# GNN kernel: reordered table-building prologue (constants, PE/ACT pipeline), reworked node-update chain and renumbered waits, edges fed in their given order, wider bound for the unclamped softplus

A Trainium2 kernel in raw Bass, reviewed for correctness before it was run.

## The reference

~~~python
import numpy as np
import jax
import jax.numpy as jnp
def _softmax(x, axis=-1):
    return jax.nn.softmax(x, axis=axis)
def _gelu(x):
    return jax.nn.gelu(x, approximate=True)
def _silu(x):
    return jax.nn.silu(x)
def _sigmoid(x):
    return jax.nn.sigmoid(x)
def _layernorm(x, axis=-1, eps=1e-05):
    m = jnp.mean(x, axis=axis, keepdims=True)
    v = jnp.var(x, axis=axis, keepdims=True)
    return (x - m) / jnp.sqrt(v + eps)
def _scatter_add(tgt, idx, src, axis=0):
    return tgt.at[idx].add(src)
def _segment_sum(src, seg, n):
    return jax.ops.segment_sum(src, seg, n)
kernel_name = 'mk_gnn_preln_d2_gnn_r32_430687'
def setup_inputs(seed: int=0):
    np.random.seed(seed)
    _w = jnp.asarray
    def _rec_inputs():
        import jax
        import jax.numpy as jnp
        _gk = jax.random.key(seed)
        x = -0.0005121 + 1.001 * jax.random.normal(jax.random.fold_in(_gk, 1), (3125, 64), jnp.float32)
        _s = jax.random.randint(jax.random.fold_in(_gk, 2), (50000,), 0, 3125, jnp.int32)
        _d = jax.random.randint(jax.random.fold_in(_gk, 3), (50000,), 0, 3125, jnp.int32)
        _loop = jnp.arange(3125, dtype=jnp.int32)
        src = jnp.concatenate([_s, _d, _loop])
        dst = jnp.concatenate([_d, _s, _loop])
        _o = jnp.argsort(dst, stable=True)
        src = src[_o]
        dst = dst[_o]
        edge_attr_64 = -9.77346e-05 + 0.999888 * jax.random.normal(jax.random.fold_in(_gk, 12), (103125, 64), jnp.float32)
        edge_weight = jax.random.uniform(jax.random.fold_in(_gk, 14), (103125,), jnp.float32, 0.0, 0.999998)
        return (x, src, dst, edge_attr_64, edge_weight)
    x, src, dst, edge_attr_64, edge_weight = _rec_inputs()
    def _L0_gnn_setup():
        import jax, jax.numpy as jnp
        import numpy as np
        N_NODES = 50000
        N_EDGES = 25000
        ATOM_F = 64
        NBR_F = 64
        EPS = 1e-05
        def batch_norm(x, gamma, beta):
            mu = x.mean(axis=0)
            var = x.var(axis=0)
            return gamma * (x - mu) * jax.lax.rsqrt(var + EPS) + beta
        key = jax.random.key(seed)
        ks = jax.random.split(key, 8)
        d_in = 2 * ATOM_F + NBR_F
        d_out = 2 * ATOM_F
        return {'atom_in_fea': jax.random.normal(ks[0], (N_NODES, ATOM_F), dtype=jnp.float32), 'nbr_fea': jax.random.normal(ks[1], (N_EDGES, NBR_F), dtype=jnp.float32), 'edge_src': jax.random.randint(ks[2], (N_EDGES,), 0, N_NODES), 'edge_dst': jax.random.randint(ks[3], (N_EDGES,), 0, N_NODES), 'W_full': jax.random.normal(ks[4], (d_in, d_out), dtype=jnp.float32) / np.sqrt(d_in), 'b_full': jnp.zeros((d_out,), dtype=jnp.float32), 'bn1_g': jnp.ones((d_out,), dtype=jnp.float32), 'bn1_b': jnp.zeros((d_out,), dtype=jnp.float32), 'bn2_g': jnp.ones((ATOM_F,), dtype=jnp.float32), 'bn2_b': jnp.zeros((ATOM_F,), dtype=jnp.float32)}
    _L0_gnn_all = _L0_gnn_setup()
    _L0_gnn_in = {k: v for k, v in _L0_gnn_all.items() if k in ('W_full', 'b_full', 'bn1_g', 'bn1_b', 'bn2_g', 'bn2_b')}
    del _L0_gnn_all
    def _L1_gnn_setup():
        import jax, jax.numpy as jnp
        import numpy as np
        N, E, DIN, DOUT = (50000, 25000, 64, 64)
        key = jax.random.key(seed)
        k1, k2, k3, k4, k5 = jax.random.split(key, 5)
        x = jax.random.normal(k1, (N, DIN), dtype=jnp.float32)
        edge_index = jax.random.randint(k2, (2, E), 0, N, dtype=jnp.int64)
        edge_attr = jax.random.uniform(k3, (E,), dtype=jnp.float32)
        W = jax.random.normal(k4, (DIN, DOUT), dtype=jnp.float32) / np.sqrt(DIN)
        b = jax.random.normal(k5, (DOUT,), dtype=jnp.float32) * 0.01
        return {'x': x, 'edge_index': edge_index, 'edge_attr': edge_attr, 'return_attention_weights': 0, 'W': W, 'b': b}
    _L1_gnn_all = _L1_gnn_setup()
    _L1_gnn_in = {k: v for k, v in _L1_gnn_all.items() if k in ('W', 'b')}
    del _L1_gnn_all
    return {'x': x, 'src': src, 'dst': dst, 'edge_attr_64': edge_attr_64, 'edge_weight': edge_weight, 'L0_gnn_W_full': _L0_gnn_in['W_full'], 'L0_gnn_b_full': _L0_gnn_in['b_full'], 'L0_gnn_bn1_g': _L0_gnn_in['bn1_g'], 'L0_gnn_bn1_b': _L0_gnn_in['bn1_b'], 'L0_gnn_bn2_g': _L0_gnn_in['bn2_g'], 'L0_gnn_bn2_b': _L0_gnn_in['bn2_b'], 'L1_gnn_W': _L1_gnn_in['W'], 'L1_gnn_b': _L1_gnn_in['b']}
def reference(x, src, dst, edge_attr_64, edge_weight, L0_gnn_W_full, L0_gnn_b_full, L0_gnn_bn1_g, L0_gnn_bn1_b, L0_gnn_bn2_g, L0_gnn_bn2_b, L1_gnn_W, L1_gnn_b):
    import jax
    import jax.numpy as jnp
    def _L0_gnn_ref(atom_in_fea, nbr_fea, edge_src, edge_dst, W_full, b_full, bn1_g, bn1_b, bn2_g, bn2_b):
        import jax, jax.numpy as jnp
        import numpy as np
        N_NODES = 50000
        N_EDGES = 25000
        ATOM_F = 64
        NBR_F = 64
        EPS = 1e-05
        def batch_norm(x, gamma, beta):
            mu = x.mean(axis=0)
            var = x.var(axis=0)
            return gamma * (x - mu) * jax.lax.rsqrt(var + EPS) + beta
        atom_src = atom_in_fea[edge_src]
        atom_dst = atom_in_fea[edge_dst]
        total = jnp.concatenate([atom_src, atom_dst, nbr_fea], axis=1)
        total = batch_norm(total @ W_full + b_full, bn1_g, bn1_b)
        filter_fea, core_fea = jnp.split(total, 2, axis=1)
        nbr_msg = jax.nn.sigmoid(filter_fea) * jax.nn.softplus(core_fea)
        atom_update = jax.ops.segment_sum(nbr_msg, edge_dst, num_segments=atom_in_fea.shape[0])
        return jax.nn.softplus(atom_in_fea + batch_norm(atom_update, bn2_g, bn2_b))
    def _L1_gnn_ref(x, edge_index, edge_attr, return_attention_weights, W, b):
        import jax, jax.numpy as jnp
        import numpy as np
        N, E, DIN, DOUT = (50000, 25000, 64, 64)
        n = x.shape[0]
        src, dst = (edge_index[0], edge_index[1])
        deg = jax.ops.segment_sum(jnp.ones_like(src, dtype=x.dtype), dst, num_segments=n)
        dis = jnp.where(deg > 0, jax.lax.rsqrt(jnp.maximum(deg, 1)), jnp.zeros_like(deg))
        norm = dis[src] * dis[dst]
        h = x @ W
        msg = h[src] * norm[:, None]
        out = jax.ops.segment_sum(msg, dst, num_segments=n) + b
        return out
    edge_index = jnp.stack([src, dst])
    h = jnp.maximum(_layernorm(x, axis=-1), 0.0)
    x = x + _L0_gnn_ref(h, edge_attr_64, src, dst, L0_gnn_W_full, L0_gnn_b_full, L0_gnn_bn1_g, L0_gnn_bn1_b, L0_gnn_bn2_g, L0_gnn_bn2_b)
    h = jnp.maximum(_layernorm(x, axis=-1), 0.0)
    x = x + _L1_gnn_ref(h, edge_index, edge_weight, 0, L1_gnn_W, L1_gnn_b)
    return x
_drawn_inputs = setup_inputs
def setup_inputs(seed=0):
    import zlib
    import numpy as np
    out = dict(_drawn_inputs(seed))
    spreads = {'L0_gnn_b_full': (0.0, 0.8),
     'L0_gnn_bn1_g': (1.0, 0.2),
     'L0_gnn_bn1_b': (0.0, 0.8),
     'L0_gnn_bn2_g': (1.0, 0.2),
     'L0_gnn_bn2_b': (0.0, 0.1)}
    factors = {'L1_gnn_b': 8.0}
    for name, (base, spread) in spreads.items():
        noise = np.random.default_rng([zlib.crc32(name.encode()), seed]).standard_normal(out[name].shape)
        drawn = base * np.exp(spread * noise) if base else spread * noise
        out[name] = jnp.asarray(drawn.astype(out[name].dtype))
    for name, factor in factors.items():
        out[name] = (out[name] * factor).astype(out[name].dtype)
    return out
~~~

## The kernel before

This version passed the check below.

Parts that the change does not touch are left out, as marked.

~~~python
import numpy as np
import concourse.bass as bass
from concourse import mybir
from contextlib import ExitStack
from functools import partial
P = 128
SLOTS = 8
GROUP = P * SLOTS
HALF = GROUP // 2
WIN = 64
WINB = 64
WINH = 32
EPS = 1e-5
CAP = 40.0
def build_gnn(nc, x, src, dst, edge_attr, w_full, b_full, bn1_g, bn1_b, bn2_g, bn2_b, w1, b1, out):
    fp32, i32, bf16, i16, u8 = (mybir.dt.float32, mybir.dt.int32, mybir.dt.bfloat16, mybir.dt.int16, mybir.dt.uint8)
    ALU, ACT, AX = mybir.AluOpType, mybir.ActivationFunctionType, mybir.AxisListType
    N, F = x.shape
    E = src.shape[0]
    D = 2 * F
    NG = -(-E // GROUP)
    NFULL = E // GROUP
    TAIL = E - NFULL * GROUP
    PAIRS = NFULL // 2
    assert NFULL % 2 == 0 and 0 < TAIL and NG == NFULL + 1 and NG <= P
    NT = 25
    NP = N // NT
    assert NP * NT == N and NP <= P
    NW, NWB = -(-N // WIN), -(-N // WINB)
# ... lines 30 to 32 left out
    HI = -(-N // P)
    SHIFT = (P // WINH).bit_length() - 1
# ... lines 35 to 79 left out
    TAIL_LOADS = sum((full > 0) + (rest > 0) for _, full, rest in tail_halves)
    h_tab = nc.dram_tensor("h_tab", (N, F), fp32).ap()
    b_tab = nc.dram_tensor("b_tab", (N + WINB, D), fp32).ap()
    total_d = nc.dram_tensor("total_d", (D, NG * GROUP), fp32).ap()
    affine_d = nc.dram_tensor("affine_d", (D, 3), fp32).ap()
    g_tab = nc.dram_tensor("g_tab", (N, F), fp32).ap()
    ctx = ExitStack()
    with ctx:
        def sb(name, shape, dt=fp32, scope=None):
            return (scope or ctx).enter_context(nc.sbuf_tensor(name, shape, dt))
        def psum(name, shape, scope):
            return scope.enter_context(nc.psum_tensor(name, shape, fp32))
        def sem(name):
            return ctx.enter_context(nc.semaphore(name))
        X = sb("X", [NP, NT, F])
        H = sb("H", [NP, NT, F])
# ... lines 96 to 111 left out
        def settle(eng):
            eng.sem_inc(passed, 1)
        def when_fits(eng, emit, flag=fits_i):
            fits = eng.value_load(flag[0:1, 0:1], min_val=0, max_val=1)
            with eng.If(fits == 1):
# ... lines 117 to 119 left out
        with ExitStack() as st:
# ... lines 121 to 124 left out
            HT = sb("HT", [F + 1, NT, NP], fp32, st)
# ... lines 126 to 128 left out
            spread = sb("spread", [NG, 4, P], fp32, st)
            ends = sb("ends", [P, 2, 2 * NG], fp32, st)
            gaps = sb("gaps", [P, 3, 2 * NG], fp32, st)
            part = sb("part", [P, 1], fp32, st)
            flag = sb("flag", [P, 4], fp32, st)
            ps_t = [psum(f"ps_t{i}", [F, 4, NP], st) for i in range(2)]
            ps_b = [psum(f"ps_b{i}", [NP, 4, D], st) for i in range(2)]
            ps_g = psum("ps_g", [P, 4, NG], st)
            x_in, d_in, w_in = sem("x_in"), sem("d_in"), sem("w_in")
            consts, dve, act_ln, act_ht = sem("consts"), sem("dve"), sem("act_ln"), sem("act_ht")
            h_ready, ht_ps, b_ps, b_sb = sem("h_ready"), sem("ht_ps"), sem("b_ps"), sem("b_sb")
            spread_ready, spread_ps, tabs_out = sem("spread_ready"), sem("spread_ps"), sem("tabs_out")
            zero_ready, ones_ready = sem("zero_ready"), sem("ones_ready")
            fills = [(at, min(tail_halves[1][0], GROUP - at)) for at in range(TAIL, GROUP, tail_halves[1][0])]
            chunks = [(c, min(4, NT - 4 * c)) for c in range(-(-NT // 4))]
            with nc.Block() as block:
                @block.sync
                def _(sp):
                    sp.dma_start(X[:, :, :], x.rearrange("(p t) f -> p t f", t=NT)).then_inc(x_in, 16)
                    sp.dma_start(d_rows[0:NFULL, :], dst[0:NFULL * GROUP].rearrange("(g e) -> g e", e=GROUP)).then_inc(d_in, 16)
                    sp.dma_start(d_rows[NFULL:NG, 0:TAIL], dst[NFULL * GROUP:E].rearrange("(g e) -> g e", g=1)).then_inc(d_in, 16)
                    for at, n in fills:
                        sp.dma_start(d_rows[NFULL:NG, at:at + n], dst[E - n:E].rearrange("(g e) -> g e", g=1)).then_inc(d_in, 16)
                    sp.dma_start(w_dst[0:F, :], w_full[F:2 * F, :]).then_inc(w_in, 16)
                    sp.dma_start(w_dst[F:F + 1, :], b_full.rearrange("(a f) -> a f", a=1)).then_inc(w_in, 16)
                    sp.dma_start(w_edge[0:F, :], w_full[0:F, :]).then_inc(w_in, 16)
                    sp.dma_start(w_edge[F:D, :], w_full[2 * F:3 * F, :]).then_inc(w_in, 16)
                    sp.wait_ge(zero_ready, 1)
                    sp.dma_start(b_tab[N:N + WINB, :], zero_rows[:, :]).then_inc(tabs_out, 16)
                    sp.wait_ge(h_ready, 1)
                    sp.dma_start(h_tab.rearrange("(p t) f -> p t f", t=NT), H[:, :, :]).then_inc(tabs_out, 16)
                    sp.wait_ge(b_sb, len(chunks))
                    sp.dma_start(b_tab[0:N, :].rearrange("(p t) f -> p t f", t=NT), Brows[:, :, :]).then_inc(tabs_out, 16)
                    sp.wait_ge(tabs_out, 48)
                @block.gpsimd
                def _(pool):
                    nc.gpsimd.memset(zero_rows[:, :], 0.0).then_inc(zero_ready, 1)
                    nc.gpsimd.memset(ident[:, :], 0.0).then_inc(consts, 1)
                    nc.gpsimd.iota(part[:, :], pattern=[[0, 1]], base=0, channel_multiplier=1,
                                   allow_small_or_imprecise_dtypes=True).then_inc(consts, 1)
                    nc.gpsimd.iota(iota_w[:, :], pattern=[[1, WIN]], base=0, channel_multiplier=0,
                                   allow_small_or_imprecise_dtypes=True).then_inc(consts, 1)
                    nc.gpsimd.iota(win_p[:, :], pattern=[[WINB, NWB]], base=0, channel_multiplier=1,
                                   allow_small_or_imprecise_dtypes=True).then_inc(consts, 1)
                    nc.gpsimd.iota(win_c[:, :], pattern=[[WIN, NW]], base=0, channel_multiplier=0,
                                   allow_small_or_imprecise_dtypes=True).then_inc(consts, 1)
                    nc.gpsimd.memset(count[:, :, :].bitcast(i32), 0).then_inc(consts, 1)
                    nc.gpsimd.memset(agg[:, :], 0.0).then_inc(consts, 1)
                    pool.wait_ge(consts, 7)
                    nc.gpsimd.affine_select(out=ident[:, :], in_=ident[:, :], compare_op=ALU.not_equal, fill=1.0,
                                            base=0, pattern=[[-1, P]], channel_multiplier=1).then_inc(consts, 1)
                @block.vector
                def _(v):
                    done = [0]
                    def step(ins):
                        done[0] += 1
                        ins.then_inc(dve, 1)
                        v.wait_ge(dve, done[0])
                    def per_node(k):
                        return row[:, k, :].unsqueeze(2).to_broadcast([NP, NT, F])
                    nc.vector.memset(HT[F:F + 1, :, :], 1.0).then_inc(ones_ready, 1)
                    v.wait_ge(x_in, 16)
                    step(nc.vector.reduce_sum(row[:, 0, :], X[:, :, :], axis=AX.X))
# ... lines 192 to 197 left out
                    step(nc.vector.reciprocal(row[:, 3, :], row[:, 1, :]))
                    step(nc.vector.tensor_tensor(sq[:, :, :], H[:, :, :], per_node(3), ALU.mult))
                    nc.vector.tensor_scalar(H[:, :, :], sq[:, :, :], 0.0, None, ALU.max).then_inc(h_ready, 1)
                    v.wait_ge(d_in, 16 * (2 + len(fills)))
                    halves = d_rows[:, :].rearrange("g (h e) -> g h e", h=2)
                    nc.vector.tensor_reduce(lo_hi[:, 0, :], halves, axis=AX.X, op=ALU.min)
                    step(nc.vector.tensor_reduce(lo_hi[:, 1, :], halves, axis=AX.X, op=ALU.max))
                    nc.vector.tensor_copy(spread[:, :, :], lo_hi[:, :, :].rearrange("g k h -> g (k h)").unsqueeze(2).to_broadcast([NG, 4, P])).then_inc(spread_ready, 1)
                    v.wait_ge(spread_ps, 1)
                    v.wait_ge(consts, 8)
                    for k in range(2):
                        last = nc.vector.tensor_copy(ends[:, k, :].rearrange("p (g h) -> p h g", h=2), ps_g[:, 2 * k:2 * k + 2, :])
                    step(last)
                    nc.vector.tensor_copy(base_bc[:, :, :], ends[:, 0, :].rearrange("p (g h) -> p g h", h=2))
                    nc.vector.tensor_scalar(base_p[:, :], ends[:, 0, :].rearrange("p (g h) -> p g h", h=2)[:, :, 0], part[:, 0:1], None, ALU.add)
                    nc.vector.tensor_copy(base_i[:, :], ends[0:1, 0, :])
                    step(nc.vector.memset(gaps[:, :, :], 0.0))
                    nc.vector.tensor_tensor(gaps[:, 0, :], ends[:, 1, :], ends[:, 0, :], ALU.subtract)
                    nc.vector.tensor_tensor(gaps[:, 1, 0:NG], ends[:, 1, :].rearrange("p (g h) -> p g h", h=2)[:, :, 1],
# ... lines 217 to 220 left out
                        last = nc.vector.tensor_scalar(flag[:, k:k + 1], flag[:, k:k + 1], float(limit), None, ALU.is_lt)
                    step(last)
                    step(nc.vector.tensor_tensor(flag[:, 0:1], flag[:, 0:1], flag[:, 1:2], ALU.mult))
                    step(nc.vector.tensor_tensor(flag[:, 1:2], flag[:, 0:1], flag[:, 2:3], ALU.mult))
                    step(nc.vector.tensor_copy(fits_i[:, :], flag[0:1, 1:2]))
                @block.scalar
                def _(a):
                    a.wait_ge(dve, 6)
                    nc.scalar.activation(row[:, 1, :], row[:, 2, :], ACT.Sqrt).then_inc(act_ln, 1)
                    for c, k in chunks:
                        a.wait_ge(ht_ps, c + 1)
                        nc.scalar.activation(HT[0:F, 4 * c:4 * c + k, :], ps_t[c % 2][:, 0:k, :], ACT.Copy).then_inc(act_ht, 1)
                        a.wait_ge(b_ps, c + 1)
                        nc.scalar.activation(Brows[:, 4 * c:4 * c + k, :], ps_b[c % 2][:, 0:k, :], ACT.Copy).then_inc(b_sb, 1)
                @block.tensor
                def _(pe):
                    pe.wait_ge(consts, 8)
                    pe.wait_ge(ones_ready, 1)
                    pe.wait_ge(w_in, 64)
                    pe.wait_ge(h_ready, 1)
                    for c, k in chunks:
                        if c >= 2:
                            pe.wait_ge(act_ht, c - 1)
                        for t in range(k):
                            last = nc.tensor.transpose(ps_t[c % 2][:, t, :], H[:, 4 * c + t, :], ident[0:NP, 0:NP])
                        last.then_inc(ht_ps, 1)
                        pe.wait_ge(act_ht, c + 1)
                        if c >= 2:
                            pe.wait_ge(b_sb, c - 1)
                        for t in range(k):
                            last = nc.tensor.matmul(ps_b[c % 2][:, t, :], HT[:, 4 * c + t, :], w_dst[:, :],
                                                    start=True, stop=True)
                        last.then_inc(b_ps, 1)
                    pe.wait_ge(spread_ready, 1)
                    for k in range(4):
                        last = nc.tensor.matmul(ps_g[:, k, :], spread[:, k, :], ident[0:NG, 0:NG], start=True, stop=True)
                    last.then_inc(spread_ps, 1)
        with ExitStack() as st:
            idx = sb("idx", [P, 2, SLOTS], i32, st)
            Z = sb("Z", [P, 2, SLOTS, D], fp32, st)
            ZT = sb("ZT", [D, 2, HALF], fp32, st)
            d_row = sb("d_row", [WINB, 2, GROUP], i32, st)
            hot_t = sb("hot_t", [WINB, 2, GROUP], fp32, st)
            B_win = sb("B_win", [WINB, 2, D], fp32, st)
            tot = sb("tot", [D, 2, GROUP], fp32, st)
            ps_z = [psum(f"ps_z{h}", [D, HALF], st) for h in range(2)]
# ... lines 267 to 273 left out
            HSPLIT = [(0, (HI + 1) // 2), ((HI + 1) // 2, HI)]
# ... lines 275 to 287 left out
            LEAD = 4
# ... lines 289 to 295 left out
            with nc.Block() as block:
                @block.sync
                def _(sp):
                    def stage(general):
                        def group(i, u, g, tail):
# ... lines 301 to 317 left out
                            settle(sp)
                            sp.dma_start(d_row[:, u, 0:d_cols], dst[ds(e0, d_cols)].unsqueeze(0).to_broadcast([WINB, d_cols])).then_inc(drow_in[u], 16)
                            if general:
                                with sp.Fori(0, NWB) as r:
                                    sp.wait_ge(win_used, g * NWB + r + 1)
                                    settle(sp)
                                    sp.dma_start(B_win[:, 0, :], b_tab[ds(r * WINB, WINB), :]).then_inc(bwin_in[0], 16)
                            else:
                                first = sp.value_load(base_i[0:1, ds(g * 2, 1)], min_val=0, max_val=N - 1)
                                sp.dma_start(B_win[:, u, :], b_tab[ds(first, WINB), :]).then_inc(bwin_in[u], 16)
                        pipelined(sp, [(group, 0)], NFULL)
                    when_fits(sp, stage)
                @block.gpsimd
                def _(pool):
                    def group(i, u, g, tail):
                        pool.wait_ge(zt_ps, 2 * g + 2)
                        pool.wait_ge(idx_in[u], 16 * i + 16 * (TAIL_LOADS if tail else 1))
                        settle(pool)
                        for s in range(SLOTS):
                            pool.indirect_dma_start(Z[:, u, s, 0:F], None, h_tab[:, :],
                                                    bass.IndirectOffsetOnAxis(ap=idx[:, u, s:s + 1], axis=0)).then_inc(gathered[u], 16)
                    nc.gpsimd.iota(iota_lo[:, :], pattern=[[1, P]], base=0, channel_multiplier=0).then_inc(iotas, 1)
                    nc.gpsimd.iota(iota_key[:, :], pattern=[[1, HI * WINH]], base=0, channel_multiplier=0).then_inc(iotas, 1)
# ... lines 341 to 449 left out
                def _(pe):
# ... lines 451 to 455 left out
                    def stage(general):
# ... lines 457 to 459 left out
                        def group(i, u, g, tail):
# ... lines 461 to 470 left out
                            if general:
                                def window(r, stop):
                                    pe.wait_ge(hot_ready, g * NWB + r + 1)
                                    pe.wait_ge(bwin_in[0], 16 * (g * NWB + r) + 16)
                                    rows_at_dst(u, 0, 0, stop)
                                    rows_at_dst(u, 0, 1, stop).then_inc(win_used, 1)
# ... lines 477 to 479 left out
                                window(NWB - 1, True)
                                pe.wait_ge(win_used, g * NWB + NWB + 1)
                                pe.sem_inc(tot_ps, 2)
                            else:
                                pe.wait_ge(hot_ready, g + 1)
                                pe.wait_ge(bwin_in[u], 16 * i + 16)
                                for h in range(2):
                                    rows_at_dst(u, u, h, True).then_inc(tot_ps, 1)
                            if not general:
                                for h in range(2):
# ... lines 490 to 499 left out
        with ExitStack() as st:
# ... lines 501 to 509 left out
            with nc.Block() as block:
# ... lines 511 to 522 left out
                def _(v):
# ... lines 524 to 535 left out
                    step(8, nc.vector.tensor_scalar(aff[:, 2:3], aff[:, 1:2], -1.0, CAP, ALU.mult, ALU.add))
                    def mark(n, ins):
                        ins.then_inc(bound, 1)
                        v.wait_ge(bound, n)
                    sets = stats[:, :, :].rearrange("f k (h c) -> f (k h) c", h=2)
                    mark(1, nc.vector.tensor_scalar(off[:, :], sets[:, :, 1], mv[:, 0:1], None, ALU.subtract))
                    mark(2, nc.vector.tensor_tensor(off[:, :], off[:, :], off[:, :], ALU.mult))
                    nc.vector.tensor_reduce(far[:, 0:1], off[:, :], AX.X, ALU.max).then_inc(bound, 1)
                    mark(4, nc.vector.tensor_reduce(far[:, 1:2], sets[:, :, 2], AX.X, ALU.max))
                    v.wait_ge(sq_far, 1)
                    mark(5, nc.vector.tensor_tensor(far[:, 0:1], far[:, 2:3], far[:, 3:4], ALU.add))
                    nc.vector.tensor_copy(size[:, 1:2], gb[:, 1:2]).then_inc(bound, 1)
                    mark(7, nc.vector.tensor_tensor(size[:, 0:1], far[:, 0:1], aff[:, 0:1], ALU.mult))
                    mark(8, nc.vector.tensor_scalar(size[:, 2:4], size[:, 0:2], -1.0, None, ALU.mult))
                    mark(9, nc.vector.tensor_tensor(size[:, 0:2], size[:, 0:2], size[:, 2:4], ALU.max))
                    mark(10, nc.vector.tensor_tensor(size[:, 0:1], size[:, 0:1], size[:, 1:2], ALU.add))
                    v.wait_ge(reach_ps, 1)
                    mark(11, nc.vector.tensor_reduce(reach_sb[:, 0:1], reach[:, :], AX.X, ALU.max))
                    mark(12, nc.vector.tensor_scalar(reach_sb[:, 1:2], reach_sb[:, 0:1], 0.1 * CAP, None, ALU.is_lt))
                    mark(13, nc.vector.tensor_copy(bounded_i[:, :], reach_sb[:, 1:2]))
                @block.scalar
                def _(a):
                    a.wait_ge(bn, 2)
                    nc.scalar.activation(tmp[:, 1:2], tmp[:, 0:1], ACT.Sqrt).then_inc(rt, 1)
                    a.wait_ge(bound, 4)
                    nc.scalar.activation(far[:, 2:4], far[:, 0:2], ACT.Sqrt).then_inc(sq_far, 1)
                @block.tensor
                def _(pe):
                    pe.wait_ge(bound, 10)
                    nc.tensor.transpose(reach[:, :], size[:, 0:1], ident[:, :]).then_inc(reach_ps, 1)
        class WindowSums:
            def __init__(self, name, st, into, rows, places):
# ... lines 568 to 582 left out
            def load_dst(self, sp, u, g, tail):
# ... lines 584 to 588 left out
                load_by_edge(sp, lambda p, h, q: by_half(self.d_e, u)[p, h, q], dst, g, tail, self.d_in[u])
            def one_hot(self, v, u, place, base, count):
                nc.vector.tensor_scalar(self.rel[:, place, :], self.d_e[:, u, :], base, None, ALU.subtract).then_inc(self.rel_ready, 1)
                v.wait_ge(self.rel_ready, count + 1)
                return nc.vector.tensor_tensor(self.hot[:, place, :, :],
                                               iota_w[:, :].unsqueeze(1).to_broadcast([P, SLOTS, WIN]),
# ... lines 595 to 622 left out
            def all_windows(self, v, i, u, g, tail):
                self.dst_arrived(v, i, u, g, tail)
                settle(v)
                with v.Fori(0, NW) as r:
                    k = g * NW + r
                    v.wait_ge(self.added, k + 2)
                    self.one_hot(v, u, 0, win_c[:, ds(r, 1)], k).then_inc(self.hot_ready, 1)
                    v.wait_ge(self.summed, k + 3)
                    window = self.into[0:self.rows, ds(r * WIN, WIN)]
                    nc.vector.tensor_tensor(window, window, self.ps[0][:, :], ALU.add).then_inc(self.added, 1)
                v.sem_inc(self.d_used, 1)
            def products(self, pe, general, lhs, g, b, u):
                def tiles(place, hots):
                    for s in range(SLOTS):
# ... lines 637 to 649 left out
        with ExitStack() as st:
# ... lines 651 to 669 left out
            with nc.Block() as block:
# ... lines 671 to 781 left out
                def _(pool):
# ... lines 783 to 785 left out
                    def core_affine(n, b, k, last):
# ... lines 787 to 790 left out
                        nc.gpsimd.tensor_scalar(y[:, b, 0:nu, :], Ct[:, b, 0:nu, :], core[:, 0:1], core[:, 1:2],
                                                ALU.mult, ALU.add).then_inc(y_r, 1)
                    def multiply(wide, n, b, k, last):
                        nu = 1 if last else 2
                        at = (slice(None), b, slice(0, nu), slice(None))
                        pool.wait_ge(sig_r, k + 1)
                        if wide:
                            pool.wait_ge(soft_r, k + 3)
                        pool.wait_ge(msg_ps, 2 * k + 2)
                        nc.gpsimd.tensor_tensor(msg_t[at], sig[at], soft[at], ALU.mult).then_inc(msg_t_r, 1)
                    def stage(wide):
                        product = partial(multiply, wide)
# ... lines 803 to 829 left out
        with ExitStack() as st:
            U = sb("U", [F + 1, N], fp32, st)
            V = sb("V", [NP, NT, F + 1], fp32, st)
# ... lines 833 to 840 left out
            NSTAT = -(-N // 512)
# ... lines 842 to 847 left out
            with nc.Block() as block:
                @block.sync
                def _(sp):
                    sp.dma_start(gb2[:, 0:1], bn2_g.rearrange("(f a) -> f a", a=1)).then_inc(p_in, 16)
                    sp.dma_start(gb2[:, 1:2], bn2_b.rearrange("(f a) -> f a", a=1)).then_inc(p_in, 16)
                    sp.dma_start(b1_bc[:, :], b1.unsqueeze(0).to_broadcast([NP, F])).then_inc(p_in, 16)
                    sp.wait_ge(g_ready, 1)
                    sp.dma_start(g_tab.rearrange("(p t) f -> p t f", t=NT), T2[:, :, :]).then_inc(g_out, 16)
                    sp.wait_ge(g_out, 16)
                @block.gpsimd
                def _(pool):
                    nc.gpsimd.memset(agg2[:, :], 0.0).then_inc(zeros2, 1)
                    nc.gpsimd.memset(agg2_l[:, :], 0.0).then_inc(zeros2, 1)
                    pool.wait_ge(zeros2, 2)
                @block.vector
                def _(v):
                    done = [0]
                    def step(ins):
                        done[0] += 1
                        ins.then_inc(nd, 1)
                        v.wait_ge(nd, done[0])
                    def per_node(k):
                        return nrow[:, k, :].unsqueeze(2).to_broadcast([NP, NT, F])
                    step(nc.vector.reduce_max(deg_max[F:F + 1, 0:1], agg[F:F + 1, 0:N], axis=AX.X))
                    step(nc.vector.tensor_scalar(deg_max[F:F + 1, 1:2], deg_max[F:F + 1, 0:1], 255.5, None, ALU.is_lt))
                    step(nc.vector.tensor_copy(few[:, :], deg_max[F:F + 1, 1:2]))
                    step(nc.vector.tensor_tensor(counted_i[:, :], few[:, :], fits_i[:, :], ALU.mult))
                    step(nc.vector.memset(ab[:, 0:1], 1.0))
                    step(nc.vector.memset(ab[:, 1:2], 0.0))
                    for k in range(NSTAT):
                        last = nc.vector.bn_stats(stats2[:, k, :], agg[0:F, cuts[k]:cuts[k + 1]])
                    step(last)
                    step(nc.vector.bn_aggr(mv2[:, 0:2], stats2[:, :, :].rearrange("f k s -> f (k s)")))
                    step(nc.vector.tensor_scalar(mv2[:, 2:3], mv2[:, 1:2], EPS, None, ALU.add))
                    v.wait_ge(na, 1)
                    step(nc.vector.reciprocal(mv2[:, 4:5], mv2[:, 3:4]))
                    v.wait_ge(p_in, 48)
                    step(nc.vector.tensor_tensor(ab[0:F, 0:1], mv2[:, 4:5], gb2[:, 0:1], ALU.mult))
                    step(nc.vector.tensor_tensor(mv2[:, 5:6], mv2[:, 0:1], ab[0:F, 0:1], ALU.mult))
                    step(nc.vector.tensor_tensor(ab[0:F, 1:2], gb2[:, 1:2], mv2[:, 5:6], ALU.subtract))
                    step(nc.vector.tensor_scalar(U[:, :], agg[:, 0:N], ab[:, 0:1], ab[:, 1:2], ALU.mult, ALU.add))
                    v.wait_ge(v_sb, len(vchunks))
                    step(nc.vector.tensor_tensor(T1[:, :, :], V[:, :, 0:F], H[:, :, :], ALU.add))
                    step(nc.vector.tensor_scalar(T2[:, :, :], T1[:, :, :], CAP, None, ALU.min))
                    step(nc.vector.tensor_scalar(nrow[:, 0, :], V[:, :, F], 1.0, None, ALU.max))
                    step(nc.vector.tensor_scalar(nrow[:, 1, :], V[:, :, F], 0.5, None, ALU.is_gt))
                    v.wait_ge(na, 3)
                    step(nc.vector.tensor_tensor(T1[:, :, :], T1[:, :, :], T2[:, :, :], ALU.max))
                    step(nc.vector.tensor_tensor(X1[:, :, :], X[:, :, :], T1[:, :, :], ALU.add))
                    v.wait_ge(na, 4)
                    step(nc.vector.reciprocal(nrow[:, 3, :], nrow[:, 2, :]))
                    step(nc.vector.tensor_tensor(dis[:, :], nrow[:, 3, :], nrow[:, 1, :], ALU.mult))
                    step(nc.vector.reduce_sum(nrow[:, 0, :], X1[:, :, :], axis=AX.X))
                    step(nc.vector.tensor_scalar(nrow[:, 1, :], nrow[:, 0, :], 1.0 / F, None, ALU.mult))
                    step(nc.vector.tensor_tensor(T1[:, :, :], X1[:, :, :], per_node(1), ALU.subtract))
                    step(nc.vector.tensor_tensor(T2[:, :, :], T1[:, :, :], T1[:, :, :], ALU.mult))
                    step(nc.vector.reduce_sum(nrow[:, 0, :], T2[:, :, :], axis=AX.X))
                    step(nc.vector.tensor_scalar(nrow[:, 3, :], nrow[:, 0, :], 1.0 / F, EPS, ALU.mult, ALU.add))
                    v.wait_ge(na, 5)
                    step(nc.vector.reciprocal(nrow[:, 5, :], nrow[:, 4, :]))
                    step(nc.vector.tensor_tensor(T2[:, :, :], T1[:, :, :], per_node(5), ALU.mult))
                    step(nc.vector.tensor_scalar(T1[:, :, :], T2[:, :, :], 0.0, None, ALU.max))
                    nc.vector.tensor_tensor(T2[:, :, :], T1[:, :, :], dis[:, :].unsqueeze(2).to_broadcast([NP, NT, F]),
                                            ALU.mult).then_inc(g_ready, 1)
                    nc.vector.tensor_tensor(out_b[:, :, :], X1[:, :, :], b1_bc[:, :].unsqueeze(1).to_broadcast([NP, NT, F]),
                                            ALU.add)
                @block.scalar
                def _(a):
                    a.wait_ge(nd, 9)
                    nc.scalar.activation(mv2[:, 3:4], mv2[:, 2:3], ACT.Sqrt).then_inc(na, 1)
                    for c, k in vchunks:
                        a.wait_ge(v_ps, c + 1)
                        nc.scalar.activation(V[:, 7 * c:7 * c + k, :], ps_v[c][:, 0:k, :], ACT.Copy).then_inc(v_sb, 1)
                    a.preload_act_table_set("natural_log_exp_and_others")
                    a.wait_ge(nd, 16)
                    nc.scalar.activation(T2[:, :, :], T2[:, :, :], ACT.Exp).then_inc(na, 1)
                    a.wait_ge(na, 2)
                    nc.scalar.activation(T2[:, :, :], T2[:, :, :], ACT.Ln, bias=1.0).then_inc(na, 1)
                    a.wait_ge(nd, 17)
                    nc.scalar.activation(nrow[:, 2, :], nrow[:, 0, :], ACT.Sqrt).then_inc(na, 1)
                    a.wait_ge(nd, 28)
                    nc.scalar.activation(nrow[:, 4, :], nrow[:, 3, :], ACT.Sqrt).then_inc(na, 1)
                @block.tensor
                def _(pe):
                    pe.wait_ge(nd, 14)
                    nodes = U[:, :].rearrange("f (p t) -> f t p", t=NT)
                    for c, k in vchunks:
                        for t in range(k):
                            last = nc.tensor.transpose(ps_v[c][:, t, :], nodes[:, 7 * c + t, :], ident[0:F + 1, 0:F + 1])
                        last.then_inc(v_ps, 1)
        with ExitStack() as st:
            idx2 = sb("idx2", [P, 2, SLOTS], i32, st)
            R = sb("R", [P, 2, SLOTS, F], fp32, st)
            sums = WindowSums("c", st, agg2, F, 1)
            G = sb("G", [P, HI, F], fp32, st)
# ... lines 943 to 945 left out
            NCHUNK = 10
            CHUNK = -(-N // NCHUNK)
# ... lines 948 to 956 left out
            with nc.Block() as block:
# ... lines 958 to 976 left out
                @block.gpsimd
                def _(pool):
                    def stage(general):
                        if not general:
                            settle(pool)
                            return
                        def group(i, u, g, tail):
                            pool.wait_ge(idx2_in[u], 16 * i + 16 * (TAIL_LOADS if tail else 1))
                            settle(pool)
                            for s in range(SLOTS):
                                pool.indirect_dma_start(R[:, u, s, :], None, g_tab[:, :],
                                                        bass.IndirectOffsetOnAxis(ap=idx2[:, u, s:s + 1], axis=0)).then_inc(rows_in[u], 16)
                        groups(pool, group)
                    when_fits(pool, stage, counted_i)
                T_V = 15
                @block.vector
                def _(v):
                    sums.start_vector(v)
                    def by_product():
                        def convert(c, d0, n):
                            if c >= 2:
                                v.wait_ge(prod, 2 * c - 2)
                            nc.vector.tensor_copy(cnt_b[:, c % 2, 0:T_V, 0:n], count[:, 0:T_V, d0:d0 + n]).then_inc(cvt_v, 1)
                        nc.vector.memset(G[:, N // P:HI, :], 0.0).then_inc(g_zero, 1)
                        for chunk in dchunks[:2]:
# ... lines 1002 to 1024 left out
                def _(a):
                    def stage(general):
# ... lines 1027 to 1029 left out
                        def convert(c, d0, n):
                            if c >= 2:
                                a.wait_ge(prod, 2 * c - 2)
                            nc.scalar.activation(cnt_b[:, c % 2, T_V:HI, 0:n], count[:, T_V:HI, d0:d0 + n], ACT.Copy).then_inc(cvt_a, 1)
                        def take(c, d0, n):
                            a.wait_ge(prod, 2 * c + 1)
                            nc.scalar.activation(agg2[:, d0:d0 + n], ps_hm[c % 2][:, 0:n], ACT.Copy).then_inc(prod_sb, 1)
                            a.wait_ge(prod, 2 * c + 2)
                            nc.scalar.activation(agg2_l[:, d0:d0 + n], ps_l[c % 2][:, 0:n], ACT.Copy).then_inc(prod_sb, 1)
                        for k in range(len(dchunks) + 1):
                            if k < len(dchunks):
# ... lines 1041 to 1045 left out
                def _(pe):
                    pe.sem_inc(rows_used, 2)
                    sums.start_tensor(pe)
                    def stage(general):
# ... lines 1050 to 1065 left out
                        def group(i, u, g, tail):
                            pe.wait_ge(rows_in[u], 16 * SLOTS * i + 16 * SLOTS)
                            sums.products(pe, general, lambda s: R[:, u, s, :], g, 0, u)
                            pe.wait_ge(sums.summed, (g + 1) * NW + 2)
                            pe.sem_inc(rows_used, 1)
                        groups(pe, group)
                    when_fits(pe, stage, counted_i)
        with ExitStack() as st:
            W1 = sb("W1", [2 * F, F], fp32, st)
            O = sb("O", [NP, NT, F], fp32, st)
# ... lines 1076 to 1079 left out
            with nc.Block() as block:
                @block.sync
                def _(sp):
                    for k in range(2):
                        sp.dma_start(W1[k * F:(k + 1) * F, :], w1[:, :]).then_inc(w1_in, 16)
                    sp.wait_ge(o_sb, len(ochunks))
                    sp.dma_start(out.rearrange("(p t) f -> p t f", t=NT), O[:, :, :]).then_inc(stored, 16)
                    sp.wait_ge(stored, 16)
                @block.vector
                def _(v):
                    for c, k in ochunks:
                        at = (slice(None), slice(8 * c, 8 * c + k), slice(None))
                        v.wait_ge(o_ps, c + 1)
                        nc.vector.tensor_tensor(O[at], ps_o[c][:, 0:k, :],
                                                dis[:, 8 * c:8 * c + k].unsqueeze(2).to_broadcast([NP, k, F]), ALU.mult).then_inc(o_mul, 1)
                        v.wait_ge(o_mul, c + 1)
                        nc.vector.tensor_tensor(O[at], O[at], out_b[at], ALU.add).then_inc(o_sb, 1)
# ... lines 1097 to 1103 left out
                            nc.tensor.matmul(ps_o[c][:, t, :], nodes[:, 8 * c + t, :], W1[:, :], start=True, stop=False)
                            last = nc.tensor.matmul(ps_o[c][:, t, :], nodes_l[:, 8 * c + t, :], W1[0:F, :], start=False, stop=True)
                        last.then_inc(o_ps, 1)
INPUTS = ["x", "src", "dst", "edge_attr_64", "L0_gnn_W_full", "L0_gnn_b_full", "L0_gnn_bn1_g", "L0_gnn_bn1_b",
          "L0_gnn_bn2_g", "L0_gnn_bn2_b", "L1_gnn_W", "L1_gnn_b"]
def kernel(**inputs):
    import concourse.bacc as bacc
    from concourse.bass_utils import run_bass_kernel_spmd as run
    nc = bacc.Bacc("TRN2", target_bir_lowering=False, num_devices=1)
    def mix(k, a):
        if k in ("src", "dst"):
            return a.reshape(3125, 33).T.reshape(-1)
        if k == "edge_attr_64":
            return a.reshape(3125, 33, 64).transpose(1, 0, 2).reshape(-1, 64)
        return a
    arrays = {"in_" + k: np.ascontiguousarray(mix(k, inputs[k])) for k in INPUTS}
    args = [nc.dram_tensor(k, v.shape, mybir.dt.from_np(v.dtype), kind="ExternalInput").ap() for k, v in arrays.items()]
    result = nc.dram_tensor("out_0", inputs["x"].shape, mybir.dt.float32, kind="ExternalOutput").ap()
    build_gnn(nc, *args, result)
    r = run(nc, [arrays], core_ids=[0])
    return r.results[0]["out_0"]
~~~

## The change

The prologue builds the identity and partition index ahead of `iota_w`, `win_p`, `win_c`, `count` and `agg`, moving those fills behind them on a semaphore of their own. It computes the window spreads on TensorE before the node table, and skews transposes, products and ScalarE copies by one chunk so the two engines overlap. In the node update, the degree test moves off the critical path, and relu, layer-norm scale and degree scale fuse into one instruction. The host passes sorted edges unpermuted, and the softplus bound becomes 0.99·CAP, so the fast paths run.

~~~diff
--- before.py
+++ after.py
@@ -134,8 +134,9 @@
             ps_t = [psum(f"ps_t{i}", [F, 4, NP], st) for i in range(2)]
             ps_b = [psum(f"ps_b{i}", [NP, 4, D], st) for i in range(2)]
             ps_g = psum("ps_g", [P, 4, NG], st)
             x_in, d_in, w_in = sem("x_in"), sem("d_in"), sem("w_in")
+            fills_set = sem("fills_set")
             consts, dve, act_ln, act_ht = sem("consts"), sem("dve"), sem("act_ln"), sem("act_ht")
             h_ready, ht_ps, b_ps, b_sb = sem("h_ready"), sem("ht_ps"), sem("b_ps"), sem("b_sb")
             spread_ready, spread_ps, tabs_out = sem("spread_ready"), sem("spread_ps"), sem("tabs_out")
             zero_ready, ones_ready = sem("zero_ready"), sem("ones_ready")
@@ -165,19 +166,20 @@
                     nc.gpsimd.memset(zero_rows[:, :], 0.0).then_inc(zero_ready, 1)
                     nc.gpsimd.memset(ident[:, :], 0.0).then_inc(consts, 1)
                     nc.gpsimd.iota(part[:, :], pattern=[[0, 1]], base=0, channel_multiplier=1,
                                    allow_small_or_imprecise_dtypes=True).then_inc(consts, 1)
-                    nc.gpsimd.iota(iota_w[:, :], pattern=[[1, WIN]], base=0, channel_multiplier=0,
-                                   allow_small_or_imprecise_dtypes=True).then_inc(consts, 1)
-                    nc.gpsimd.iota(win_p[:, :], pattern=[[WINB, NWB]], base=0, channel_multiplier=1,
-                                   allow_small_or_imprecise_dtypes=True).then_inc(consts, 1)
-                    nc.gpsimd.iota(win_c[:, :], pattern=[[WIN, NW]], base=0, channel_multiplier=0,
-                                   allow_small_or_imprecise_dtypes=True).then_inc(consts, 1)
-                    nc.gpsimd.memset(count[:, :, :].bitcast(i32), 0).then_inc(consts, 1)
-                    nc.gpsimd.memset(agg[:, :], 0.0).then_inc(consts, 1)
-                    pool.wait_ge(consts, 7)
+                    pool.wait_ge(consts, 2)
                     nc.gpsimd.affine_select(out=ident[:, :], in_=ident[:, :], compare_op=ALU.not_equal, fill=1.0,
                                             base=0, pattern=[[-1, P]], channel_multiplier=1).then_inc(consts, 1)
+                    nc.gpsimd.iota(iota_w[:, :], pattern=[[1, WIN]], base=0, channel_multiplier=0,
+                                   allow_small_or_imprecise_dtypes=True).then_inc(fills_set, 1)
+                    nc.gpsimd.iota(win_p[:, :], pattern=[[WINB, NWB]], base=0, channel_multiplier=1,
+                                   allow_small_or_imprecise_dtypes=True).then_inc(fills_set, 1)
+                    nc.gpsimd.iota(win_c[:, :], pattern=[[WIN, NW]], base=0, channel_multiplier=0,
+                                   allow_small_or_imprecise_dtypes=True).then_inc(fills_set, 1)
+                    nc.gpsimd.memset(count[:, :, :].bitcast(i32), 0).then_inc(fills_set, 1)
+                    nc.gpsimd.memset(agg[:, :], 0.0).then_inc(fills_set, 1)
+                    pool.wait_ge(fills_set, 5)
                 @block.vector
                 def _(v):
                     done = [0]
                     def step(ins):
@@ -203,9 +205,9 @@
                     nc.vector.tensor_reduce(lo_hi[:, 0, :], halves, axis=AX.X, op=ALU.min)
                     step(nc.vector.tensor_reduce(lo_hi[:, 1, :], halves, axis=AX.X, op=ALU.max))
                     nc.vector.tensor_copy(spread[:, :, :], lo_hi[:, :, :].rearrange("g k h -> g (k h)").unsqueeze(2).to_broadcast([NG, 4, P])).then_inc(spread_ready, 1)
                     v.wait_ge(spread_ps, 1)
-                    v.wait_ge(consts, 8)
+                    v.wait_ge(consts, 3)
                     for k in range(2):
                         last = nc.vector.tensor_copy(ends[:, k, :].rearrange("p (g h) -> p h g", h=2), ps_g[:, 2 * k:2 * k + 2, :])
                     step(last)
                     nc.vector.tensor_copy(base_bc[:, :, :], ends[:, 0, :].rearrange("p (g h) -> p g h", h=2))
@@ -226,36 +228,46 @@
                 @block.scalar
                 def _(a):
                     a.wait_ge(dve, 6)
                     nc.scalar.activation(row[:, 1, :], row[:, 2, :], ACT.Sqrt).then_inc(act_ln, 1)
-                    for c, k in chunks:
-                        a.wait_ge(ht_ps, c + 1)
-                        nc.scalar.activation(HT[0:F, 4 * c:4 * c + k, :], ps_t[c % 2][:, 0:k, :], ACT.Copy).then_inc(act_ht, 1)
-                        a.wait_ge(b_ps, c + 1)
-                        nc.scalar.activation(Brows[:, 4 * c:4 * c + k, :], ps_b[c % 2][:, 0:k, :], ACT.Copy).then_inc(b_sb, 1)
+                    for c in range(len(chunks) + 1):
+                        if c < len(chunks):
+                            k = chunks[c][1]
+                            a.wait_ge(ht_ps, c + 1)
+                            nc.scalar.activation(HT[0:F, 4 * c:4 * c + k, :], ps_t[c % 2][:, 0:k, :], ACT.Copy).then_inc(act_ht, 1)
+                        if c >= 1:
+                            d, k = chunks[c - 1]
+                            a.wait_ge(b_ps, c)
+                            nc.scalar.activation(Brows[:, 4 * d:4 * d + k, :], ps_b[d % 2][:, 0:k, :], ACT.Copy).then_inc(b_sb, 1)
                 @block.tensor
                 def _(pe):
-                    pe.wait_ge(consts, 8)
-                    pe.wait_ge(ones_ready, 1)
-                    pe.wait_ge(w_in, 64)
-                    pe.wait_ge(h_ready, 1)
-                    for c, k in chunks:
+                    pe.wait_ge(consts, 3)
+                    pe.wait_ge(spread_ready, 1)
+                    for k in range(4):
+                        last = nc.tensor.matmul(ps_g[:, k, :], spread[:, k, :], ident[0:NG, 0:NG], start=True, stop=True)
+                    last.then_inc(spread_ps, 1)
+                    def transposes(c, k):
                         if c >= 2:
                             pe.wait_ge(act_ht, c - 1)
                         for t in range(k):
                             last = nc.tensor.transpose(ps_t[c % 2][:, t, :], H[:, 4 * c + t, :], ident[0:NP, 0:NP])
                         last.then_inc(ht_ps, 1)
+                    def products(c, k):
                         pe.wait_ge(act_ht, c + 1)
                         if c >= 2:
                             pe.wait_ge(b_sb, c - 1)
                         for t in range(k):
                             last = nc.tensor.matmul(ps_b[c % 2][:, t, :], HT[:, 4 * c + t, :], w_dst[:, :],
                                                     start=True, stop=True)
                         last.then_inc(b_ps, 1)
-                    pe.wait_ge(spread_ready, 1)
-                    for k in range(4):
-                        last = nc.tensor.matmul(ps_g[:, k, :], spread[:, k, :], ident[0:NG, 0:NG], start=True, stop=True)
-                    last.then_inc(spread_ps, 1)
+                    pe.wait_ge(ones_ready, 1)
+                    pe.wait_ge(w_in, 64)
+                    pe.wait_ge(h_ready, 1)
+                    for c in range(len(chunks) + 1):
+                        if c < len(chunks):
+                            transposes(*chunks[c])
+                        if c >= 1:
+                            products(*chunks[c - 1])
         with ExitStack() as st:
             idx = sb("idx", [P, 2, SLOTS], i32, st)
             Z = sb("Z", [P, 2, SLOTS, D], fp32, st)
             ZT = sb("ZT", [D, 2, HALF], fp32, st)
@@ -550,9 +562,9 @@
                     mark(9, nc.vector.tensor_tensor(size[:, 0:2], size[:, 0:2], size[:, 2:4], ALU.max))
                     mark(10, nc.vector.tensor_tensor(size[:, 0:1], size[:, 0:1], size[:, 1:2], ALU.add))
                     v.wait_ge(reach_ps, 1)
                     mark(11, nc.vector.tensor_reduce(reach_sb[:, 0:1], reach[:, :], AX.X, ALU.max))
-                    mark(12, nc.vector.tensor_scalar(reach_sb[:, 1:2], reach_sb[:, 0:1], 0.1 * CAP, None, ALU.is_lt))
+                    mark(12, nc.vector.tensor_scalar(reach_sb[:, 1:2], reach_sb[:, 0:1], 0.99 * CAP, None, ALU.is_lt))
                     mark(13, nc.vector.tensor_copy(bounded_i[:, :], reach_sb[:, 1:2]))
                 @block.scalar
                 def _(a):
                     a.wait_ge(bn, 2)
@@ -867,12 +879,8 @@
                         ins.then_inc(nd, 1)
                         v.wait_ge(nd, done[0])
                     def per_node(k):
                         return nrow[:, k, :].unsqueeze(2).to_broadcast([NP, NT, F])
-                    step(nc.vector.reduce_max(deg_max[F:F + 1, 0:1], agg[F:F + 1, 0:N], axis=AX.X))
-                    step(nc.vector.tensor_scalar(deg_max[F:F + 1, 1:2], deg_max[F:F + 1, 0:1], 255.5, None, ALU.is_lt))
-                    step(nc.vector.tensor_copy(few[:, :], deg_max[F:F + 1, 1:2]))
-                    step(nc.vector.tensor_tensor(counted_i[:, :], few[:, :], fits_i[:, :], ALU.mult))
                     step(nc.vector.memset(ab[:, 0:1], 1.0))
                     step(nc.vector.memset(ab[:, 1:2], 0.0))
                     for k in range(NSTAT):
                         last = nc.vector.bn_stats(stats2[:, k, :], agg[0:F, cuts[k]:cuts[k + 1]])
@@ -885,8 +893,12 @@
                     step(nc.vector.tensor_tensor(ab[0:F, 0:1], mv2[:, 4:5], gb2[:, 0:1], ALU.mult))
                     step(nc.vector.tensor_tensor(mv2[:, 5:6], mv2[:, 0:1], ab[0:F, 0:1], ALU.mult))
                     step(nc.vector.tensor_tensor(ab[0:F, 1:2], gb2[:, 1:2], mv2[:, 5:6], ALU.subtract))
                     step(nc.vector.tensor_scalar(U[:, :], agg[:, 0:N], ab[:, 0:1], ab[:, 1:2], ALU.mult, ALU.add))
+                    step(nc.vector.reduce_max(deg_max[F:F + 1, 0:1], agg[F:F + 1, 0:N], axis=AX.X))
+                    step(nc.vector.tensor_scalar(deg_max[F:F + 1, 1:2], deg_max[F:F + 1, 0:1], 255.5, None, ALU.is_lt))
+                    step(nc.vector.tensor_copy(few[:, :], deg_max[F:F + 1, 1:2]))
+                    step(nc.vector.tensor_tensor(counted_i[:, :], few[:, :], fits_i[:, :], ALU.mult))
                     v.wait_ge(v_sb, len(vchunks))
                     step(nc.vector.tensor_tensor(T1[:, :, :], V[:, :, 0:F], H[:, :, :], ALU.add))
                     step(nc.vector.tensor_scalar(T2[:, :, :], T1[:, :, :], CAP, None, ALU.min))
                     step(nc.vector.tensor_scalar(nrow[:, 0, :], V[:, :, F], 1.0, None, ALU.max))
@@ -904,17 +916,15 @@
                     step(nc.vector.reduce_sum(nrow[:, 0, :], T2[:, :, :], axis=AX.X))
                     step(nc.vector.tensor_scalar(nrow[:, 3, :], nrow[:, 0, :], 1.0 / F, EPS, ALU.mult, ALU.add))
                     v.wait_ge(na, 5)
                     step(nc.vector.reciprocal(nrow[:, 5, :], nrow[:, 4, :]))
-                    step(nc.vector.tensor_tensor(T2[:, :, :], T1[:, :, :], per_node(5), ALU.mult))
-                    step(nc.vector.tensor_scalar(T1[:, :, :], T2[:, :, :], 0.0, None, ALU.max))
-                    nc.vector.tensor_tensor(T2[:, :, :], T1[:, :, :], dis[:, :].unsqueeze(2).to_broadcast([NP, NT, F]),
-                                            ALU.mult).then_inc(g_ready, 1)
+                    step(nc.vector.tensor_tensor(nrow[:, 1, :], nrow[:, 5, :], dis[:, :], ALU.mult))
+                    nc.vector.scalar_tensor_tensor(T2[:, :, :], T1[:, :, :], 0.0, per_node(1), ALU.max, ALU.mult).then_inc(g_ready, 1)
                     nc.vector.tensor_tensor(out_b[:, :, :], X1[:, :, :], b1_bc[:, :].unsqueeze(1).to_broadcast([NP, NT, F]),
                                             ALU.add)
                 @block.scalar
                 def _(a):
-                    a.wait_ge(nd, 9)
+                    a.wait_ge(nd, 5)
                     nc.scalar.activation(mv2[:, 3:4], mv2[:, 2:3], ACT.Sqrt).then_inc(na, 1)
                     for c, k in vchunks:
                         a.wait_ge(v_ps, c + 1)
                         nc.scalar.activation(V[:, 7 * c:7 * c + k, :], ps_v[c][:, 0:k, :], ACT.Copy).then_inc(v_sb, 1)
@@ -928,9 +938,9 @@
                     a.wait_ge(nd, 28)
                     nc.scalar.activation(nrow[:, 4, :], nrow[:, 3, :], ACT.Sqrt).then_inc(na, 1)
                 @block.tensor
                 def _(pe):
-                    pe.wait_ge(nd, 14)
+                    pe.wait_ge(nd, 10)
                     nodes = U[:, :].rearrange("f (p t) -> f t p", t=NT)
                     for c, k in vchunks:
                         for t in range(k):
                             last = nc.tensor.transpose(ps_v[c][:, t, :], nodes[:, 7 * c + t, :], ident[0:F + 1, 0:F + 1])
@@ -1109,15 +1119,9 @@
 def kernel(**inputs):
     import concourse.bacc as bacc
     from concourse.bass_utils import run_bass_kernel_spmd as run
     nc = bacc.Bacc("TRN2", target_bir_lowering=False, num_devices=1)
-    def mix(k, a):
-        if k in ("src", "dst"):
-            return a.reshape(3125, 33).T.reshape(-1)
-        if k == "edge_attr_64":
-            return a.reshape(3125, 33, 64).transpose(1, 0, 2).reshape(-1, 64)
-        return a
-    arrays = {"in_" + k: np.ascontiguousarray(mix(k, inputs[k])) for k in INPUTS}
+    arrays = {"in_" + k: np.ascontiguousarray(inputs[k]) for k in INPUTS}
     args = [nc.dram_tensor(k, v.shape, mybir.dt.from_np(v.dtype), kind="ExternalInput").ap() for k, v in arrays.items()]
     result = nc.dram_tensor("out_0", inputs["x"].shape, mybir.dt.float32, kind="ExternalOutput").ap()
     build_gnn(nc, *args, result)
     r = run(nc, [arrays], core_ids=[0])
~~~

## The check

The check is the build for the chip, then a run in the instruction-level simulator with its race detector on. The run must end, and the outputs must be finite and agree with the reference within bounds. The ways it can end:

A. it passes
B. a data race: two accesses to the same memory (SBUF, PSUM or DRAM) that nothing orders, a PSUM bank conflict among them
C. a semaphore race: a wait that different increments can meet, or an increment or clear that is not ordered with a wait and can change what the wait sees
D. deadlock or hang: instructions wait on each other for ever, whether the build finds the cycle, the simulator stops, or the run times out
E. NaN or inf turns up in an output or on the way
F. wrong values: finite, but they differ from the reference by more than the check allows
G. a read of memory that was never written or still holds another tile's data, or an access out of bounds
H. the build refuses the kernel: no space, an operand or instruction that the hardware rules do not allow, or a check of the builder such as low-precision accumulation
I. the chip stops the program with an error

## The review, before the run

**PE/ACT skew in the prologue (most rewritten).** `NT = 25` gives 7 chunks, the last of width 1.
- TensorE order is T0, T1, P0, T2, P1, …, T6, P5, P6. ScalarE order is H0, H1, B0, H2, B1, …, H6, B5, B6.
- T(c) rewrites `ps_t[c % 2]` after `pe.wait_ge(act_ht, c - 1)`, which is the copy of chunk c-2. This is right.
- P(c) waits `act_ht, c + 1`, its own HT chunk. It also waits `b_sb, c - 1`, the copy out of `ps_b[c % 2]` for chunk c-2. This is right.
- ScalarE's `a.wait_ge(b_ps, c)` pairs with `chunks[c - 1]` and `ps_b[d % 2]`. This is right.
- Deadlock walk: H2 needs T2, which needs `act_ht` 1. B1 needs P1, which needs `act_ht` 2. P2 needs `act_ht` 3 (H2) and `b_sb` 1 (B0). Each is issued earlier on the other engine, and the pattern repeats to B6. Sync's `b_sb, 7` is met.

**PSUM banks.** `ps_t` is 4·125·4 = 2000 bytes, `ps_b` 2048 and `ps_g` 4·101·4 = 1616, so there are five banks. Unaligned placement would have made a `ps_t1` slice straddle a bank in the old version, which passed, so tensors are taken as bank-aligned. VectorE's read of `ps_g` now overlaps TensorE writes to `ps_t` and `ps_b`, and ScalarE reads of them. Those are other banks. The skewed pairs always use opposite parities.

**Spread matmul first.** TensorE waits `consts, 3` and `spread_ready`. VectorE raises `spread_ready` after `h_ready` and needs nothing from TensorE until `spread_ps`, so there is no cycle. ScalarE's first Sqrt depends only on `dve, 6`.

**Constants.** `consts` gets two increments, the wait for 2, then `affine_select` as the third. VectorE's `part` and TensorE's `ident` are both covered by 3. `fills_set` gets five increments, and Pool waits for 5 before the block ends. `iota_w`, `win_p`, `win_c`, `count` and `agg` have no visible reader in this block. The hidden vector lines here are layer-norm and gap arithmetic.

**Renumbered `nd`.** The new steps run:
- memset 1 and 2, bn_stats 3, bn_aggr 4, variance plus EPS 5, matching `a.wait_ge(nd, 5)`;
- reciprocal 6, then 7 to 9 for the affine, U 10, matching `pe.wait_ge(nd, 10)`;
- degree test 11 to 14, T1 15, T2 min 16, nrow0 17, and the second variance at 28.

ScalarE's untouched waits for 16, 17 and 28 still name the right steps, since four steps moved but stayed ahead of 15. The degree test only reads `agg`. `counted_i` is next needed in the following block.

**Fused relu and scale.** 1/std is positive, so max(T1·r, 0)·dis equals max(T1, 0)·(r·dis).
- `nrow[:, 1, :]` held the mean. Its last reader finished under `step` before step 30 overwrites it.
- T1 still holds x minus mean. T2's squares were consumed by the waited `reduce_sum`.
- `g_ready` fires on the fused instruction, and sync stores T2 after it.
- The broadcast operand has the form already used with `tensor_tensor`. All operands start at partition 0, so the cross-quadrant hazard on the Trainium skill's "VectorE: DVE Perf Modes" page does not arise.

**Paths now taken.** Sorted dst has about 33 edges per node, so a 1024-edge group spans about 32 nodes, inside the 64-wide window. `fits_i` should be 1, and with degrees far below 255 `counted_i` should be 1 too. The bound is roughly sqrt(256)≈16 to 17 standard deviations times a gain up to about 1.7, plus beta. That is about 30, under 39.6, so the unclamped softplus runs. True arguments near 10 leave exp and ln finite, and even 39.6 gives about 1.6e17. Removing the host permutation leaves sums unchanged because src, dst and edge attributes were permuted together.

**Least trust.** The sorted-edge paths are partly out of sight and were not taken by the previous input order. Nothing in the diff edits them, and the buffers they share with the prologue are filled before the block ends. A smaller doubt is the positional order of `scalar_tensor_tensor`, which reads as out, in0, scalar, in1, op0, op1.

Chances: A 86%, B 4%, C 1%, D 2%, E 1%, F 3%, G 1%, H 2%, I 0%.

Forecast: A

## The result

The version passed the check.

## Which parts matter

Each of these was run through the same check:

- the change without its part at lines 138 to 180 (from `consts, dve, act_ln, act_ht = sem("consts"), sem("dve"), sem("act_ln")`) of the kernel before: failed with a data race ("RaceCondition: Single-core race (core 0) / WRITE(ident) without proper synchronization with prior op READ(ident) which is PE instruction #4, but this WRITE is only synchronized with PE instructions through #0. / Prior Instruction I-174 :  PE Matmult out=[dt.float32@ps_g_set+303:[[404, 128], [1, 101]]] in=[dt.float32@ident_set:[[128, 101], [1, 101]], dt.float32@spread_set+384:[[512, 101], [1, 128]]] start_tensor_calc=True stop_tensor_calc=True tile_size=(128, 128) tile_position=(0, 0)  update:S[spread_ps]++1")
- the change without its part at lines 247 to 257 (from `pe.wait_ge(act_ht, c + 1)`) of the kernel before: failed with a data race ("PsumBankConflict: PSUM bank conflict (core 0): DVE READ(ps_g) and the earlier PE WRITE(ps_g) both use PSUM bank 4, partitions 0-31, and nothing orders them: the earlier instruction is PE instruction #8 and engine DVE is only synchronized with PE instructions through #4. Two engines may not access one 2048-byte PSUM bank within the same 32-partition quadrant at the same time, reads included and whether or not their bytes overlap (here partitions 0-127 on PE and 0-127 on DVE): the bank is one single-ported RAM per partition and the hardware does not arbitr")

## Why

The version passed. The two runs with a part left out mark the prologue places where ordering is tight. Both are mixtures of old and new code.

**`ident` and the short `consts` count.** TensorE now starts with `pe.wait_ge(consts, 3)`. That is correct only because Pool was reordered with it. The `ident` memset and the `part` iota make two increments, `pool.wait_ge(consts, 2)` follows, and `affine_select` is the third. A value of 3 therefore means `ident` is finished.

The run that kept the old constants order beside the new TensorE code shows the slip. There the third increment is the `iota_w` iota, and `affine_select` is the eighth. The detector reported "WRITE(ident) without proper synchronization with prior op READ(ident) which is PE instruction #4". The printed operands (`ps_g_set+303`, `spread_set+384`, `update:S[spread_ps]++1`) identify it as the spread product of k = 3, the last of the four. The number 3 was the same, but it named a different event.

**`ps_g`.** VectorE reads it after `v.wait_ge(spread_ps, 1)`, while TensorE goes on to the transposes and products. Nothing orders those later writes against the read, and nothing needs to, since they go to `ps_t` and `ps_b`.

By the printed lines, the second run keeps the new leading spread products and also the old trailing copy, and loses the loop that calls the transposes. That gives eight TensorE products into `ps_g`. It matches the report: the conflicting write is "PE instruction #8", VectorE is synchronised "only ... through #4", and the place is "PSUM bank 4". A fifth bank for `ps_g` fits two banks each for `ps_t` and `ps_b`. The spread products had to move, not be duplicated.

**The skew by one chunk.** Neither run tests this alone; the code carries it.
- `pe.wait_ge(act_ht, c - 1)` means chunk c-2 has left `ps_t[c % 2]`.
- `pe.wait_ge(b_sb, c - 1)` protects `ps_b[c % 2]` in the same way.
- `pe.wait_ge(act_ht, c + 1)` gives products c its own HT chunk.
- ScalarE runs H0, H1, B0, H2, B1 in the mirrored order, so every count waited for is raised by something issued earlier.

**Renumbered `nd`.** Variance plus EPS is step 5 and `U` is step 10, which match `a.wait_ge(nd, 5)` and `pe.wait_ge(nd, 10)`. The four degree steps are now 11 to 14, so `T1` is still 15 and the untouched waits on 16, 17 and 28 stay right.

Had `a.wait_ge(nd, 9)` been left, VectorE would stop first, at `v.wait_ge(na, 1)` with `nd` at 5. ScalarE would wait for 9 before the Sqrt that raises `na`. Neither could move (not run).

**Fused instruction.** The factor 1/std is positive, so it can pass through the maximum. `nrow[:, 1, :]` is free by step 30, because its mean was consumed by the waited step 25. `g_ready` sits on the fused instruction.

**Not settled.** No run shows which branch `fits_i`, `counted_i` or `bounded_i` selected. The new bound `0.99 * CAP` and the removal of `mix` were not left out separately, so their shares in the pass are known only by reading. Whether the reordering saves time is not shown.

## On a chip

No chip run is shown, so the accuracy of ScalarE's Sqrt, Exp and Ln tables there is open; the Trainium skill's "ScalarE: Activation LUTs" page says they are not exact to fp32, and whether the simulator models that is not shown. The gain in time is likewise unmeasured.

## The review in hindsight

The forecast was right. Two steps decided it. The first counted `consts` afresh: "`consts` gets two increments, the wait for 2, then `affine_select` as the third." The run with the old constants order fails exactly where that count would have been wrong.

The second was the bank argument: "VectorE's read of `ps_g` now overlaps TensorE writes to `ps_t` and `ps_b`, and ScalarE reads of them. Those are other banks." The review inferred bank alignment from sizes and from the old version's pass. The second run supports it, since the tool names bank 4 for `ps_g`.

The step-by-step renumbering of `nd`, including the untouched waits, closed one possible hang.

Besides the expected values of `fits_i` and `counted_i`, one estimate stayed unproved: the softplus bound of "about 30, under 39.6", and with it the claim that "the unclamped softplus runs". The pass does not show which softplus branch ran.

## What to carry to other kernels

When producers on a counted semaphore are reordered, restate for each waiter which instruction its number now names: the same `consts` value of 3 was right with one Pool order and a race on `ident` with the other. When work moves to an earlier place on an engine, make sure that the old copy is gone and that every later write on that engine goes to a different PSUM bank or 32-partition quadrant from the one another engine is reading, unless something orders the write after that read. Move the producer side and the waiter side together, since the first left-out run broke on half a move.
